# Transformer block: multi-head attention followed by a top-k mixture of experts

A Trainium2 kernel in raw Bass, and a series of changes to it. Each change is traced through the code, then its result is given.

The kernel runs in raw Bass with one instruction stream per engine and counting semaphores between them. `attention_stage` goes over 8 batches of 1024 tokens: the tensor engine computes scores, value products and small `job` matmuls, the Scalar engine takes exponentials, the Vector engine does maxima, splits and normalization statistics, and the Pool normalizes and adds the residual. `expert_stage` goes over 16 groups of 512 tokens and runs 16 routed experts and one shared expert on each, with a second normalization and residual at the end. The sync engine issues the DMAs; single buffers such as `x_res`, `attn_out` and `y` are reused for every half batch or group, and counts on `x1_ready`, `x1_stored`, `out_ready` and `out_stored` say when each is free or full. In the passing kernel these four semaphores start with one opening increment, so that the first waits are met.

## The inputs

The reference program's inputs, by name, type and shape:

~~~text
L0_attn_query: float32 [8, 1024, 256]
L0_attn_mask: int32 [2, 512]
L0_attn_q_w: float32 [256, 256]
L0_attn_q_b: float32 [256]
L0_attn_k_w: float32 [256, 256]
L0_attn_k_b: float32 [256]
L0_attn_v_w: float32 [256, 256]
L0_attn_v_b: float32 [256]
L0_attn_out_w: float32 [256, 256]
L0_attn_out_b: float32 [256]
L0_ffn_gate_w: float32 [16, 256]
L0_ffn_w_gate: float32 [16, 256, 128]
L0_ffn_w_up: float32 [16, 256, 128]
L0_ffn_w_down: float32 [16, 128, 256]
L0_ffn_sw_gate: float32 [256, 128]
L0_ffn_sw_up: float32 [256, 128]
L0_ffn_sw_down: float32 [128, 256]
~~~

## The kernel

This version passes the check below. Parts that the changes do not touch are left out, as marked.

~~~python
import concourse.bass as bass
from concourse import mybir
from contextlib import ExitStack
BATCHES, SEQ, D = 8, 1024, 256
HEADS = 16
DH = D // HEADS
CH = 128
CHUNKS = SEQ // CH
HALF = SEQ // 2
HC = HALF // CH
KD = D // 128
QUADS = HEADS // 4
STEPS = 2 * QUADS
UNITS = STEPS * CHUNKS
VW = DH + 1
EXPERTS, HID, TOPK = 16, 128, 8
ALL_E = EXPERTS + 1
TOKENS = BATCHES * SEQ
GROUP = 512
GROUPS = TOKENS // GROUP
EPS = 1e-5
RSQRT_SEED = 0x5F3759DF
# ... lines 23 to 25 left out
ALU = mybir.AluOpType
ACT = mybir.ActivationFunctionType
AX_X = mybir.AxisListType.X
PARTS = [(0, 0), (1, 0), (0, 1)]
JOBS = {
# ... lines 31 to 41 left out
PER_BATCH = {"XT": 4, "QK": 8, "V": 4, "SH": 8, "OT": 8, "CT": 4, "OP": 4}
def wait_apart(engine, semaphore, value, passed):
    engine.wait_ge(semaphore, value)
    engine.sem_inc(passed, 1)
def attention_stage(nc, x, x1, wq, wk, wv, wo, biases, ob, ident_dram):
# ... lines 47 to 49 left out
    with ctx:
        def sb(name, shape, dt=F32):
            return ctx.enter_context(nc.sbuf_tensor(name, shape, dt))
        def pb(name, shape):
            return ctx.enter_context(nc.psum_tensor(name, shape, F32))
        def sem(name):
            return ctx.enter_context(nc.semaphore(name))
# ... lines 57 to 123 left out
        job_hi = {k: sem(f"{k}_hi") for k in ("XT", "QK", "CT")}
        def nth(kind, B, i):
            return B * PER_BATCH[kind] + (i + 1)
        STACK_INC = 16 * 28
        block = ctx.enter_context(nc.Block())
        @block.sync
        def _(sp):
# ... lines 131 to 135 left out
            for i in range(2):
                sp.dma_start(out_bias[:, i, :], ob.partition_broadcast(128)).then_inc(const_loaded, 16)
            def load_x(B):
                sp.dma_start(x_in[:, :, :], xv[:, bass.ds(B * CHUNKS, CHUNKS), :]).then_inc(x_loaded, 16)
            def load_stack(B, q, first):
                sp.wait_ge(job_read["QK"], nth("QK", B, 7))
                if not first:
                    sp.wait_ge(st_ready, 2 * (UNITS * (B - 1) + 16 * (q + 1)))
                for j in range(4):
                    h = 4 * q + j
                    src = slice(DH * (h % 8), DH * (h % 8) + DH)
                    m, base = h // 8, 64 * (j % 2)
                    Q, K = q_stack[q][j // 2], k_stack[q][j // 2]
                    for dst, rows, part in ((Q, 0, compact["q"][0]), (Q, 16, compact["q"][1]), (Q, 48, compact["q"][0]),
                                            (K, 0, compact["k"][0]), (K, 16, compact["k"][0]), (K, 48, compact["k"][1])):
                        sp.dma_start(dst[base + rows:base + rows + DH, :].bitcast(F32),
                                     part[src, m, :].bitcast(F32)).then_inc(stack_loaded[q], 16)
                    sp.dma_start(Q[base + 32:base + 33, :].bitcast(F32),
                                 Q[base + 33:base + 34, :].bitcast(F32)).then_inc(stack_loaded[q], 16)
            def load_shift(B, s):
                q, f = (s // 2) % QUADS, s % 2
                sp.wait_ge(job_read["SH"], nth("SH", B, s))
                for j in range(4):
                    row = 64 * (j % 2) + 32
                    sp.dma_start(q_stack[q][j // 2][row:row + 1, f * HALF:(f + 1) * HALF].bitcast(F32),
                                 shift_row[f][HC * j:HC * (j + 1), :].bitcast(F32)).then_inc(shift_loaded, 16)
            def load_residual(B, f):
                wait_apart(sp, x1_stored, 16 * (2 * B + f + 1), passed["sp"])
                sp.dma_start(x_res[:, :, :], xv[:, bass.ds(B * CHUNKS + f * HC, HC), :]).then_inc(res_loaded, 16)
            def store_x1(B, f):
                wait_apart(sp, x1_ready, 2 * B + f + 2, passed["sp"])
                sp.dma_start(x1v[:, bass.ds(B * CHUNKS + f * HC, HC), :], x_res[:, :, :]).then_inc(x1_stored, 16)
            sp.sem_inc(x1_stored, 16)
            for q in range(3):
                sp.wait_ge(stacks_set, 5 * (q + 1))
                load_stack(0, q, True)
            load_shift(0, 0)
            def batch(b, first, last):
                if first:
                    sp.wait_ge(stacks_set, 5 * QUADS)
                load_stack(b, 3, first)
                if not first:
                    load_residual(b - 1, 0)
                if not last:
                    wait_apart(sp, job_ready["XT"], nth("XT", b, 3), passed["sp"])
                    load_x(b + 1)
                load_shift(b, 1)
                if not first:
                    store_x1(b - 1, 0)
                    load_residual(b - 1, 1)
                load_shift(b, 2)
                if not first:
                    store_x1(b - 1, 1)
                load_shift(b, 3)
                load_shift(b, 4)
                load_shift(b, 5)
                if not last:
                    load_stack(b + 1, 0, False)
                    load_stack(b + 1, 1, False)
                load_shift(b, 6)
                load_shift(b, 7)
                if not last:
                    load_stack(b + 1, 2, False)
                    load_shift(b, 8)
            batch(0, True, False)
            with sp.Fori(1, BATCHES - 1) as b:
                batch(b, False, False)
            batch(BATCHES - 1, False, True)
            load_residual(BATCHES - 1, 0)
            store_x1(BATCHES - 1, 0)
            load_residual(BATCHES - 1, 1)
            store_x1(BATCHES - 1, 1)
            sp.wait_ge(x1_stored, 16 * (2 * BATCHES + 1))
        @block.tensor
        def _(pe):
            mm = nc.tensor.matmul
            before = []
            def st(U, s, kc, new_step):
                q, f = s // 2, s % 2
# ... lines 215 to 235 left out
            def pv(U, S, s, kc):
# ... lines 237 to 240 left out
                for j in range(4):
                    last = mm(o_bank[32 * j:32 * j + 32, :], v_quad[q][:, kc, VW * j:VW * j + 32],
                              probs[0 if kc % 2 == 0 else 1][:, j, :], start=(kc == 0), stop=(kc == CHUNKS - 1))
                last.then_inc(pv_done, 1)
            def job(kind, B, i):
                if before:
                    k0, B0, i0 = before.pop()
                    pe.wait_ge(job_read[k0], nth(k0, B0, i0))
                before.append((kind, B, i))
                if kind == "XT":
# ... lines 251 to 255 left out
                elif kind == "QK":
                    half, n, m = i // 4, "qk"[i // 2 % 2], i % 2
                    pe.wait_ge(job_read["XT"], nth("XT", B, 2 * half + 1))
                    steps = [(k, a, w) for k in range(KD) for a, w in PARTS]
                    for t, (k, a, w) in enumerate(steps):
                        last = mm(job_bank[:, :], w_parts[n][w][:, k, m * 128:(m + 1) * 128],
                                  xT[a][:, k, half * HALF:(half + 1) * HALF], start=(t == 0), stop=(t == len(steps) - 1))
                elif kind == "V":
                    pe.wait_ge(job_read["XT"], nth("XT", B, 3))
                    steps = [(k, a, w) for k in range(KD) for a, w in PARTS]
                    for c in (2 * i, 2 * i + 1):
# ... lines 267 to 307 left out
            def batch(b, first, last):
                if not first:
                    before.clear()
                    before.append(("OT", b - 1, 6))
                for u in range(UNITS):
                    s, kc = u // CHUNKS, u % CHUNKS
                    U, S = UNITS * b + u, STEPS * b + s
                    maxima = s + 2 < STEPS or not last
                    if kc == 0 and s % 2 == 0:
                        if maxima:
                            B2 = b if s < 6 else b + 1
                            pe.wait_ge(stack_loaded[(s // 2 + 1) % QUADS], STACK_INC * (B2 + 1))
                        pe.wait_ge(v_copied, QUADS * b + s // 2 + 1)
                    if u + 1 < UNITS:
                        st(U + 1, (u + 1) // CHUNKS, (u + 1) % CHUNKS, S + 1 if kc == CHUNKS - 1 else None)
                    elif not last:
                        st(U + 1, 0, 0, S + 1)
                    if maxima:
                        smax(S + 2, (s + 2) % STEPS, kc, 0)
                    pv(U, S, s, kc)
                    if u in JOBS:
                        kind, off, i = JOBS[u]
                        if not (off == -1 and first or off == 1 and last or last and kind == "SH" and i == STEPS):
                            job(kind, b + off, i)
                    if maxima:
                        smax(S + 2, (s + 2) % STEPS, kc, 1)
# ... lines 334 to 347 left out
        def _(act):
            def job(kind, B, i):
                act.wait_ge(job_ready[kind], nth(kind, B, i))
                if kind == "XT":
                    half, k = i // 2, i % 2
                    if not (isinstance(B, int) and B == 0):
                        act.wait_ge(job_ready["V"], nth("V", B - 1, 3))
                    nc.scalar.activation(xT[0][:, k, half * HALF:(half + 1) * HALF], job_bank[:, :],
                                         ACT.Identity).then_inc(job_hi["XT"], 1)
# ... lines 357 to 362 left out
                elif kind == "V":
                    if i == 0 and not (isinstance(B, int) and B == 0):
                        act.wait_ge(v_copied, QUADS * B)
                    nc.scalar.activation(v_stage[:, 2 * i:2 * i + 2, :, 0:DH],
                                         job_bank[:, :].rearrange("p (c h d) -> p c h d", c=2, h=HEADS),
                                         ACT.Copy).then_inc(job_read["V"], 1)
                elif kind == "CT":
                    k = i % 2
                    nc.scalar.activation(cT[0][:, k, :], job_bank[:, :], ACT.Identity,
                                         bias=bias[:, 2, k:k + 1]).then_inc(job_hi["CT"], 1)
            act.wait_ge(weights_split, 9)
            act.wait_ge(bias_set, 2)
            act.wait_ge(ones_set, 1)
            for i in range(4):
                job("XT", 0, i)
# ... lines 378 to 381 left out
            def store_o(S):
                act.wait_ge(pv_done, CHUNKS * S)
                if not (isinstance(S, int) and S == 1):
                    act.wait_ge(job_ready["OT"], S - 1)
                nc.scalar.activation(o_sb[:, :], o_bank[:, :], ACT.Copy).then_inc(o_stored, 1)
            def batch(b, first, last):
                for u in range(UNITS):
                    s, kc = u // CHUNKS, u % CHUNKS
                    U, S = UNITS * b + u, STEPS * b + s
                    for p in range(2):
                        act.wait_ge(st_ready, 2 * U + p + 1)
                        if p == 0 and not (first and u < 2):
                            act.wait_ge(pv_done, U - 1)
                        nc.scalar.activation(probs[kc % 2][:, 2 * p:2 * p + 2, :], st_bank[p][:, :, :],
                                             ACT.Exp).then_inc(exp_done, 1)
                    if kc == 0 and not (first and s == 0):
                        store_o(S)
                    if u - 1 in JOBS:
                        kind, off, i = JOBS[u - 1]
                        if kind in ("XT", "QK", "V", "CT") and not (off == -1 and first or off == 1 and last):
                            job(kind, b + off, i)
# ... lines 403 to 410 left out
        def _(dve):
            v = nc.vector
            LN_X = CHUNKS + 12
            LN_A = HC + 12
# ... lines 415 to 435 left out
            def ln_x_aggr(B, c):
                wait_apart(dve, ln_x_chain, LN_X * B + c + 1, passed["dve"])
                v.bn_aggr(mv_x[:, c, :], stats[:, c, :]).then_inc(mean_x_ready, 1)
# ... lines 439 to 442 left out
            def ln_a_stats(B, i):
                f, h = i // 2, i % 2
                H = 2 * B + f
# ... lines 446 to 450 left out
            def ln_a_rstd(B, f, n):
                H = 2 * B + f
# ... lines 453 to 463 left out
            def combine_maxima(S, f):
                dve.wait_ge(smax_read, 32 * (S + 1))
                if not (isinstance(S, int) and S == 0):
                    dve.wait_ge(job_ready["SH"], S)
                v.tensor_tensor(row_max[:, :], score_max[f][:, :, 0], score_max[f][:, :, 1],
                                ALU.max).then_inc(row_max_ready, 1)
            def job(kind, B, i):
                if kind in ("XT", "QK", "CT"):
                    dve.wait_ge(job_hi[kind], nth(kind, B, i))
                    if kind == "XT":
                        half, k = i // 2, i % 2
                        at = (slice(None), k, slice(half * HALF, (half + 1) * HALF))
                        v.tensor_tensor(xT[1][at], job_bank[:, :], xT[0][at].bitcast(F32),
                                        ALU.subtract).then_inc(job_read[kind], 1)
                    else:
                        if kind == "QK":
# ... lines 480 to 485 left out
                        v.scalar_tensor_tensor(lo, job_bank[:, :], col, hi.bitcast(F32), ALU.add,
                                               ALU.subtract).then_inc(job_read[kind], 1)
                    return
                if kind == "V":
                    return
                dve.wait_ge(job_ready[kind], nth(kind, B, i))
                if kind == "SH":
                    f = i % 2
                    S = STEPS * B + i
                    if not (isinstance(S, int) and S < 2):
                        dve.wait_ge(shift_loaded, 64 * (S - 1))
                    v.tensor_scalar(shift_row[f][:, :], job_bank[0:4 * HC, 0:CH], -1.0, None,
                                    ALU.mult).then_inc(job_read["SH"], 1)
                elif kind == "OT":
                    q, f = i // 2, i % 2
                    S = STEPS * B + i
                    o4 = job_bank[:, :].rearrange("p (c j w) -> p c j w", c=HC, j=4)
                    v.reciprocal(recip[:, :, :, :], o4[:, :, :, DH:DH + 1]).then_inc(recip_ready, 1)
                    if q == 0 and not (isinstance(B, int) and B == 0):
                        dve.wait_ge(job_ready["CT"], nth("CT", B - 1, 2 * f + 1))
                    dve.wait_ge(recip_ready, S + 1)
                    v.tensor_tensor(ctx_tok[f][:, :, 64 * q:64 * q + 64].rearrange("p c (j w) -> p c j w", j=4),
                                    o4[:, :, :, 0:DH], recip[:, :, :, :].to_broadcast([128, HC, 4, DH]),
                                    ALU.mult).then_inc(job_read["OT"], 1)
                else:
                    f, h = i // 2, i % 2
                    if h == 0:
                        dve.wait_ge(x1_ready, 2 * B + f + 1)
                    v.tensor_tensor(attn_out[:, 2 * h:2 * h + 2, :], job_bank[:, :].rearrange("p (c d) -> p c d", c=2),
                                    out_bias[:, :, :], ALU.add).then_inc(job_read["OP"], 1)
                    dve.wait_ge(job_read["OP"], nth("OP", B, i))
                    ln_a_stats(B, i)
            v.memset(v_stage[:, :, :, :], 1.0).then_inc(ones_set, 1)
            for c in range(CHUNKS):
# ... lines 520 to 548 left out
            def batch(b, first, last):
                for u in range(UNITS):
                    s, kc = u // CHUNKS, u % CHUNKS
                    S = STEPS * b + s
                    maxima = s + 2 < STEPS or not last
                    if kc == 0 and not (last and s == STEPS - 1):
                        combine_maxima(S + 1, (s + 1) % 2)
                    if u - 1 in JOBS:
                        kind, off, i = JOBS[u - 1]
                        if not (off == -1 and first or off == 1 and last or last and kind == "SH" and i == STEPS):
                            job(kind, b + off, i)
                    if maxima:
                        reduce(S + 2, (s + 2) % STEPS, kc, 0)
                    if not last and 1 <= u <= 8:
                        ln_x_stats(b + 1, u - 1)
                    if not first and (6 <= u <= 8 or 12 <= u <= 14):
                        for n in range(2):
                            ln_a_rstd(b - 1, int(u >= 12), 4 * ((u - 6) % 6) + n)
                    if maxima:
                        reduce(S + 2, (s + 2) % STEPS, kc, 1)
                    if not last and 1 <= u <= 8:
                        ln_x_aggr(b + 1, u - 1)
                    if not first and (6 <= u <= 8 or 12 <= u <= 14):
                        for n in range(2, 4):
                            ln_a_rstd(b - 1, int(u >= 12), 4 * ((u - 6) % 6) + n)
                    if not last and 9 <= u <= 11:
                        for n in range(4):
                            ln_x_rstd(b + 1, 4 * (u - 9) + n)
# ... lines 577 to 589 left out
        def _(pool):
            g = nc.gpsimd
            def set_stacks(q):
                g.memset(v_quad[q][:, :, :], 1.0).then_inc(stacks_set, 1)
                for p in range(2):
                    g.memset(q_stack[q][p][:, :].bitcast(F32), 0.0).then_inc(stacks_set, 1)
                    g.memset(k_stack[q][p][:, :].bitcast(F32), 1.0).then_inc(stacks_set, 1)
            def norm_x(B):
                wait_apart(pool, ln_x_chain, (CHUNKS + 12) * (B + 1), passed["pool"])
                for c in range(CHUNKS):
                    g.tensor_scalar(x_in[:, c, :], x_in[:, c, :], mv_x[:, c, 0:1], rstd_x[:, c:c + 1],
                                    ALU.subtract, ALU.mult).then_inc(x_normed, 1)
            def copy_v(B, q, first):
                wait_apart(pool, job_read["V"], nth("V", B, 3), passed["pool"])
                if not first:
                    wait_apart(pool, pv_done, UNITS * (B - 1) + 16 * (q + 1), passed["pool"])
                g.tensor_copy(v_quad[q][:, :, 0:4 * VW].rearrange("p c (h w) -> p c h w", h=4),
                              v_stage[:, :, 4 * q:4 * q + 4, :]).then_inc(v_copied, 1)
            def residual(B, f):
                H = 2 * B + f
                wait_apart(pool, ln_a_chain, (HC + 12) * (H + 1), passed["pool"])
                for c in range(HC):
                    g.tensor_scalar(attn_out[:, c, :], attn_out[:, c, :], mv_a[:, c, 0:1], rstd_a[:, c:c + 1],
                                    ALU.subtract, ALU.mult).then_inc(pool_chain, 1)
                wait_apart(pool, res_loaded, 16 * (H + 1), passed["pool"])
                wait_apart(pool, pool_chain, HC * (H + 1), passed["pool"])
                g.tensor_tensor(x_res[:, :, :], attn_out[:, :, :], x_res[:, :, :], ALU.add).then_inc(x1_ready, 1)
            pool.sem_inc(x1_ready, 1)
            set_stacks(0)
            norm_x(0)
            for q in range(1, QUADS):
                set_stacks(q)
            wait_apart(pool, stacks_set, 5 * QUADS, passed["pool"])
            for q in range(3):
                copy_v(0, q, True)
            def batch(b, first, last):
                copy_v(b, 3, first)
                if not first:
                    residual(b - 1, 0)
                if not last:
                    norm_x(b + 1)
                if not first:
                    residual(b - 1, 1)
                if not last:
                    for q in range(3):
                        copy_v(b + 1, q, False)
            batch(0, True, False)
            with pool.Fori(1, BATCHES - 1) as b:
                batch(b, False, False)
            batch(BATCHES - 1, False, True)
            residual(BATCHES - 1, 0)
            residual(BATCHES - 1, 1)
def expert_stage(nc, x1, out, comb_dram, gate_w, w_gate, w_up, w_down, sw_gate, sw_up, sw_down, ident_dram):
    x1v = x1.rearrange("(n p) d -> p n d", p=CH)
    outv = out.rearrange("(n p) d -> p n d", p=CH)
    GC = GROUP // CH
    WC = 3 * D
    ctx = ExitStack()
    with ctx:
        def sb(name, shape, dt=F32):
            return ctx.enter_context(nc.sbuf_tensor(name, shape, dt))
        def pb(name, shape):
            return ctx.enter_context(nc.psum_tensor(name, shape, F32))
        def sem(name):
            return ctx.enter_context(nc.semaphore(name))
# ... lines 655 to 685 left out
        h = [[sb(f"h_hi{i}", [128, GROUP], F32R), sb(f"h_lo{i}", [128, GROUP], F32R)] for i in range(2)]
        y = sb("y", [128, GC, D])
        g_bank = [pb(f"g_bank{i}", [128, GROUP]) for i in range(2)]
        u_bank = [pb(f"u_bank{i}", [128, GROUP]) for i in range(2)]
        y_bank = pb("y_bank", [128, GC, D])
        job_bank = pb("f_job_bank", [128, 512])
        names = """f_const_loaded w_hi_ready w_split gate_ready gate_chain gate_sq_ready gT_ready gT_hi gT_read
            f_x_loaded f_x_normed ln_chain f_mean_ready xT_ready xT_hi_ready xT_read sq_ready norm_chain
            lg_ready lg_read tanh_ready route_chain cbT_ready cbT_read comb_stored
            gu_ready silu_done gated_done h_done h_hi_done h_ready down_done y_stored y_chain y_mean_ready
            y_normed f_res_loaded out_ready out_stored""".split()
        S = {n: sem(n) for n in names}
        w_loaded = [sem(f"w_loaded{i}") for i in range(2)]
        cb_loaded = [sem(f"cb_loaded{i}") for i in range(4)]
        passed = {e: sem(f"f_passed_{e}") for e in ("dve", "pool", "sp")}
        block = ctx.enter_context(nc.Block())
        INTERLEAVE = 4
        LN = GC + 12
        ROUTE = 1 + 2 * GC + 4
        @block.sync
        def _(sp):
            def load_w(e):
                if e >= 2:
                    sp.wait_ge(S["w_split"], e - 1)
                if e < EXPERTS:
                    parts = (w_gate[e], w_up[e], w_down[e])
                else:
                    parts = (sw_gate, sw_up, sw_down)
                r = w_raw[e % 2]
                sp.dma_start(r[:, 0:D].rearrange("p (k h) -> p k h", k=KD),
                             parts[0].rearrange("(k p) h -> p k h", p=128)).then_inc(w_loaded[e % 2], 16)
                sp.dma_start(r[:, D:2 * D].rearrange("p (k h) -> p k h", k=KD),
                             parts[1].rearrange("(k p) h -> p k h", p=128)).then_inc(w_loaded[e % 2], 16)
                sp.dma_start(r[:, 2 * D:3 * D], parts[2]).then_inc(w_loaded[e % 2], 16)
            def load_x(g):
                sp.dma_start(x_in[:, :, :], x1v[:, bass.ds(g * GC, GC), :]).then_inc(S["f_x_loaded"], 16)
            def store_comb(g):
                wait_apart(sp, S["cbT_read"], g + 1, passed["sp"])
                sp.dma_start(comb_dram[:, bass.ds(g * GROUP, GROUP)], combT[:, :]).then_inc(S["comb_stored"], 16)
            def load_cb(g, e):
                if e == 0:
                    wait_apart(sp, S["comb_stored"], 16 * (g + 1), passed["sp"])
                n = EXPERTS * g + e
                if not (isinstance(n, int) and n < 4):
                    wait_apart(sp, S["h_done"], n - 3, passed["sp"])
                sp.dma_start(cb[e % 4][:, :],
                             comb_dram[e, bass.ds(g * GROUP, GROUP)].partition_broadcast(128)).then_inc(cb_loaded[e % 4], 16)
            def load_res(g):
                wait_apart(sp, S["out_stored"], 16 * (g + 1), passed["sp"])
                sp.dma_start(x_res[:, :, :], x1v[:, bass.ds(g * GC, GC), :]).then_inc(S["f_res_loaded"], 16)
            def store_out(g):
                wait_apart(sp, S["out_ready"], g + 2, passed["sp"])
                sp.dma_start(outv[:, bass.ds(g * GC, GC), :], x_res[:, :, :]).then_inc(S["out_stored"], 16)
            sp.sem_inc(S["out_stored"], 16)
            load_x(0)
            sp.dma_start(ident[:, :], ident_dram).then_inc(S["f_const_loaded"], 16)
            sp.dma_start(gate_raw[:, :], gate_w).then_inc(S["f_const_loaded"], 16)
            for e in range(INTERLEAVE):
                load_w(e)
            sp.wait_ge(S["xT_ready"], KD)
            load_x(1)
            store_comb(0)
            def group(g, first, last):
                for e in range(EXPERTS):
                    load_cb(g, e)
                    if first and e + INTERLEAVE < ALL_E:
                        load_w(e + INTERLEAVE)
                    if e == 1 and not first:
                        load_res(g - 1)
                    if e == 8 and not last:
                        wait_apart(sp, S["xT_ready"], KD * (g + 2), passed["sp"])
                        if isinstance(g, int):
                            if g + 2 < GROUPS:
                                load_x(g + 2)
                        else:
                            load_x(g + 2)
                    if e == 12 and not first:
                        store_out(g - 1)
                if not last:
                    store_comb(g + 1)
# ... lines 766 to 768 left out
                group(g + 1, False, False)
            group(GROUPS - 3, False, False)
            group(GROUPS - 2, False, False)
            group(GROUPS - 1, False, True)
            load_res(GROUPS - 1)
            store_out(GROUPS - 1)
            sp.wait_ge(S["out_stored"], 16 * (GROUPS + 1))
        @block.tensor
        def _(pe):
            mm = nc.tensor.matmul
            before = []
            READ = {"XT": "xT_read", "LG": "lg_read", "CB": "cbT_read", "GT": "gT_read"}
            NTH = {"XT": KD, "LG": 1, "CB": 1, "GT": KD}
# ... lines 782 to 792 left out
            def lg(g, par):
                take_bank("LG", g, 0)
                pe.wait_ge(S["xT_read"], KD * (g + 1))
                if isinstance(g, int) and g == 0:
                    pe.wait_ge(S["gT_read"], KD)
                steps = [(k, a, b) for k in range(KD) for a, b in PARTS]
                for c in range(GC):
                    for t, (k, a, b) in enumerate(steps):
                        last = mm(job_bank[:, c * EXPERTS:(c + 1) * EXPERTS], xT[par][a][:, k, c * CH:(c + 1) * CH],
                                  gT[b][:, k, :], start=(t == 0), stop=(t == len(steps) - 1))
                last.then_inc(S["lg_ready"], 1)
            def cbt(g):
                take_bank("CB", g, 0)
                pe.wait_ge(S["route_chain"], ROUTE * (g + 1))
                for c in range(GC):
                    last = nc.tensor.transpose(job_bank[0:EXPERTS, c * CH:(c + 1) * CH], comb[:, c, :], ident[:, :])
                last.then_inc(S["cbT_ready"], 1)
            def gu(g, par, e, first):
                n = ALL_E * g + e
                if first:
                    pe.wait_ge(S["w_split"], e + 1)
                if e == 0:
                    pe.wait_ge(S["xT_read"], KD * (g + 1))
# ... lines 816 to 824 left out
            def down(g, par, e):
# ... lines 826 to 835 left out
                last.then_inc(S["down_done"], 1)
            pe.wait_ge(S["f_const_loaded"], 32)
            for k in range(KD):
                take_bank("GT", 0, k)
                pe.wait_ge(S["gate_ready"], 1)
                nc.tensor.transpose(job_bank[:, 0:EXPERTS], gate_unit[:, k * 128:(k + 1) * 128],
                                    ident[0:EXPERTS, 0:EXPERTS]).then_inc(S["gT_ready"], 1)
            for k in range(KD):
                xt(0, 0, k)
# ... lines 845 to 848 left out
            def group(g, par, first, last):
                if not first:
                    before.clear()
                    before.append(("CB", g, 0))
                for e in range(ALL_E):
                    if e + 2 < ALL_E:
                        gu(g, par, e + 2, first)
                    elif not last:
                        gu(g + 1, 1 - par, e + 2 - ALL_E, False)
                    if not last and e in (5, 6):
                        xt(g + 1, 1 - par, e - 5)
                    if not last and e == 8:
                        lg(g + 1, 1 - par)
                    down(g, par, e)
                    if not last and e == 14:
                        cbt(g + 1)
# ... lines 865 to 869 left out
            group(GROUPS - 2, 0, False, False)
            group(GROUPS - 1, 1, False, True)
        @block.scalar
        def _(act):
            a_ = nc.scalar.activation
            def split_hi(e):
                act.wait_ge(w_loaded[e % 2], 48 * (e // 2 + 1))
                a_(w[0][:, e, :], w_raw[e % 2][:, :], ACT.Copy).then_inc(S["w_hi_ready"], 1)
            def xt_hi(g, par, k):
                act.wait_ge(S["xT_ready"], KD * g + k + 1)
                if not (isinstance(g, int) and g < 2):
                    act.wait_ge(S["gu_ready"], ALL_E * (g - 1))
                a_(xT[par][0][:, k, :], job_bank[:, :], ACT.Identity).then_inc(S["xT_hi_ready"], 1)
# ... lines 883 to 890 left out
            def tanh(g):
                act.wait_ge(S["lg_read"], g + 1)
                if not (isinstance(g, int) and g == 0):
                    act.wait_ge(S["route_chain"], ROUTE * g)
                a_(scores[:, :, :], logits[:, :, :], ACT.Tanh, scale=0.5).then_inc(S["tanh_ready"], 1)
            def silu(g, par, e):
                n = ALL_E * g + e
# ... lines 898 to 908 left out
                if not (isinstance(n, int) and n < 2):
                    act.wait_ge(S["down_done"], n - 1)
                i = (e + par) % 2
                a_(h[i][0][:, :], h32[i][:, :], ACT.Copy).then_inc(S["h_hi_done"], 1)
            def store_y(g):
                act.wait_ge(S["down_done"], ALL_E * (g + 1))
                act.wait_ge(S["out_ready"], g + 1)
                for i in range(2):
                    a_(y[:, 2 * i:2 * i + 2, :], y_bank[:, 2 * i:2 * i + 2, :], ACT.Copy).then_inc(S["y_stored"], 1)
            act.wait_ge(S["f_const_loaded"], 32)
            a_(gate_sq[:, :], gate_raw[:, :], ACT.Square, accum_out=gate_n[:, 0:1]).then_inc(S["gate_sq_ready"], 1)
            for c in range(GC):
                squares(0, c)
            for k in range(KD):
                act.wait_ge(S["gT_ready"], k + 1)
                a_(gT[0][:, k, :], job_bank[:, 0:EXPERTS], ACT.Identity).then_inc(S["gT_hi"], 1)
            for k in range(KD):
                xt_hi(0, 0, k)
# ... lines 927 to 929 left out
            def group(g, par, first, last):
                for e in range(ALL_E):
                    silu(g, par, e)
                    if e > 0:
                        h_hi(g, par, e - 1)
                    elif not first:
                        h_hi(g - 1, 1 - par, ALL_E - 1)
                    if e == 2 and not first:
                        store_y(g - 1)
                    if first and e + INTERLEAVE < ALL_E:
                        split_hi(e + INTERLEAVE)
                    if not last:
                        if e in (5, 6):
                            squares(g + 1, 2 * (e - 5))
                            squares(g + 1, 2 * (e - 5) + 1)
                        if e in (6, 7):
                            xt_hi(g + 1, 1 - par, e - 6)
                        if e == 11:
                            tanh(g + 1)
# ... lines 949 to 958 left out
        def _(dve):
            v = nc.vector
            def split_lo(e):
                dve.wait_ge(S["w_hi_ready"], e + 1)
                v.tensor_tensor(w[1][:, e, :], w_raw[e % 2][:, :], w[0][:, e, :].bitcast(F32),
                                ALU.subtract).then_inc(S["w_split"], 1)
            def rsqrt_step(n, dst, var_, source, guard, tmp, chain, base):
                dve.wait_ge(chain, base + n)
# ... lines 967 to 993 left out
            def norm_step(g, n):
                if n == 0:
                    dve.wait_ge(S["sq_ready"], GC * (g + 1))
                    if not (isinstance(g, int) and g == 0):
                        dve.wait_ge(S["lg_read"], g)
                rsqrt_step(n, rnorm[:, :, 0], n2[:, :], n2[:, :], (1e-24, ALU.max), newton_n[:, :],
                           S["norm_chain"], 12 * g)
# ... lines 1001 to 1004 left out
            def scale_logits(g):
                dve.wait_ge(S["lg_ready"], g + 1)
                dve.wait_ge(S["norm_chain"], 12 * (g + 1))
                if not (isinstance(g, int) and g == 0):
                    dve.wait_ge(S["tanh_ready"], g)
                v.tensor_tensor(logits[:, :, :], job_bank[:, 0:GC * EXPERTS].rearrange("p (c e) -> p c e", c=GC),
                                rnorm[:, :, :].to_broadcast([128, GC, EXPERTS]), ALU.mult).then_inc(S["lg_read"], 1)
            def route_step(g, n):
                chain, base = S["route_chain"], ROUTE * g
                if n == 0:
                    dve.wait_ge(S["tanh_ready"], g + 1)
                if n:
                    wait_apart(dve, chain, base + n, passed["dve"])
                if n == 0:
                    ins = v.tensor_scalar(scores[:, :, :], scores[:, :, :], 0.5, 0.5, ALU.mult, ALU.add)
# ... lines 1020 to 1030 left out
                elif n == 12:
                    if not (isinstance(g, int) and g == 0):
                        dve.wait_ge(S["cbT_ready"], g)
                    ins = v.tensor_tensor(comb[:, :, :], chosen[:, :, :],
                                          total[:, :, :].to_broadcast([128, GC, EXPERTS]), ALU.mult)
                ins.then_inc(chain, 1)
            def cbt_copy(g):
                dve.wait_ge(S["cbT_ready"], g + 1)
                if not (isinstance(g, int) and g == 0):
                    dve.wait_ge(S["comb_stored"], 16 * g)
                v.tensor_copy(combT[:, :], job_bank[0:EXPERTS, :]).then_inc(S["cbT_read"], 1)
            def gate(g, par, e):
                n = ALL_E * g + e
# ... lines 1044 to 1046 left out
                    dve.wait_ge(S["h_ready"], n - 1)
                if e < EXPERTS:
                    if not (isinstance(n, int) and n == 0):
                        dve.wait_ge(S["h_done"], EXPERTS * g + e)
                    v.tensor_tensor(gated[:, :], gate_act[i][:, :], u_bank[i][:, :], ALU.mult).then_inc(S["gated_done"], 1)
                    dve.wait_ge(S["gated_done"], n + 1)
                    dve.wait_ge(cb_loaded[e % 4], 16 * (EXPERTS // 4 * g + e // 4 + 1))
                    v.tensor_tensor(h32[i][:, :], gated[:, :], cb[e % 4][:, :], ALU.mult).then_inc(S["h_done"], 1)
                else:
                    v.tensor_tensor(h32[i][:, :], gate_act[i][:, :], u_bank[i][:, :], ALU.mult).then_inc(S["gated_done"], 1)
            def h_lo(g, par, e):
                n = ALL_E * g + e
                i = (e + par) % 2
# ... lines 1060 to 1062 left out
            def y_stats(g):
# ... lines 1064 to 1066 left out
                for c in range(GC):
                    wait_apart(dve, S["y_chain"], LN * g + c + 1, passed["dve"])
                    v.bn_aggr(mv_y[:, c, :], stats_y[:, c, :]).then_inc(S["y_mean_ready"], 1)
            def y_rstd(g, n):
# ... lines 1071 to 1075 left out
            for n in range(12):
                ln_rstd(0, n)
            dve.wait_ge(S["gate_sq_ready"], 1)
            for n in range(12):
                rsqrt_step(n, gate_n[:, 1:2], gate_n[:, 0:1], gate_n[:, 0:1], (1e-24, ALU.max), gate_n[:, 2:3],
                           S["gate_chain"], 0)
            dve.wait_ge(S["gate_chain"], 12)
            v.tensor_scalar(gate_unit[:, :], gate_raw[:, :], gate_n[:, 1:2], None, ALU.mult).then_inc(S["gate_ready"], 1)
            for k in range(KD):
                dve.wait_ge(S["gT_hi"], k + 1)
                v.tensor_tensor(gT[1][:, k, :], job_bank[:, 0:EXPERTS], gT[0][:, k, :].bitcast(F32),
                                ALU.subtract).then_inc(S["gT_read"], 1)
            for n in range(12):
                norm_step(0, n)
# ... lines 1090 to 1097 left out
            def group(g, par, first, last):
                for e in range(ALL_E):
                    gate(g, par, e)
                    if e > 0:
                        h_lo(g, par, e - 1)
                    elif not first:
                        h_lo(g - 1, 1 - par, ALL_E - 1)
                    if first and e + INTERLEAVE < ALL_E:
                        split_lo(e + INTERLEAVE)
                    if not last:
                        if e == 0:
                            ln_stats(g + 1, False)
                        if e in (1, 2, 3):
                            for n in range(4):
                                ln_rstd(g + 1, 4 * (e - 1) + n)
                        if e in (6, 7):
                            xt_lo(g + 1, 1 - par, e - 6)
                        if e in (7, 8, 9):
                            for n in range(4):
                                norm_step(g + 1, 4 * (e - 7) + n)
                        if e == 10:
                            scale_logits(g + 1)
                        if e in (11, 12, 13):
                            for n in range(5 * (e - 11), min(5 * (e - 10), ROUTE)):
                                route_step(g + 1, n)
                        if e == 15:
                            cbt_copy(g + 1)
                    if not first:
                        if e == 4:
                            y_stats(g - 1)
                        if e in (4, 5, 6):
                            for n in range(4):
                                y_rstd(g - 1, 4 * (e - 4) + n)
# ... lines 1131 to 1142 left out
        def _(pool):
            gp = nc.gpsimd
            def norm_x(g):
                wait_apart(pool, S["ln_chain"], LN * (g + 1), passed["pool"])
                for c in range(GC):
                    gp.tensor_scalar(x_in[:, c, :], x_in[:, c, :], mv[:, c, 0:1], rstd[:, c:c + 1],
                                     ALU.subtract, ALU.mult).then_inc(S["f_x_normed"], 1)
            def finish(g):
                wait_apart(pool, S["y_chain"], LN * (g + 1), passed["pool"])
                for c in range(GC):
                    gp.tensor_scalar(y[:, c, :], y[:, c, :], mv_y[:, c, 0:1], rstd_y[:, c:c + 1],
                                     ALU.subtract, ALU.mult).then_inc(S["y_normed"], 1)
                wait_apart(pool, S["f_res_loaded"], 16 * (g + 1), passed["pool"])
                wait_apart(pool, S["y_normed"], GC * (g + 1), passed["pool"])
                gp.tensor_tensor(x_res[:, :, :], y[:, :, :], x_res[:, :, :], ALU.add).then_inc(S["out_ready"], 1)
            pool.sem_inc(S["out_ready"], 1)
            norm_x(0)
            def group(g, first, last):
                if not last:
                    norm_x(g + 1)
                if not first:
                    finish(g - 1)
            group(0, True, False)
            with pool.Fori(1, GROUPS - 1) as g:
                group(g, False, False)
            group(GROUPS - 1, False, True)
            finish(GROUPS - 1)
def kernel(**inputs):
# ... lines 1171 to 1185 left out
    t = {n: nc.dram_tensor(f"in_{n}", v.shape, mybir.dt.from_np(v.dtype), kind="ExternalInput").ap() for n, v in laid.items()}
    out = nc.dram_tensor("out", (TOKENS, D), F32, kind="ExternalOutput").ap()
    x1 = nc.dram_tensor("x1", (TOKENS, D), F32).ap()
    comb_dram = nc.dram_tensor("comb_dram", (EXPERTS, TOKENS), F32).ap()
# ... lines 1190 to 1195 left out
~~~

## The check

Each version is built for the chip and then run in the instruction-level simulator with its race detector on. The run must end, and the outputs must be finite and agree with the reference within bounds. A version can fail by a data race (a PSUM bank conflict among them), a semaphore race, a deadlock, NaN or inf, wrong values, a read of memory that it has not written, or a refusal by the build. The simulator fills memory that was never written with NaN and refuses most reads of bytes that still belong to an earlier tile.

## Change 1, to the kernel above

~~~diff
--- before.py
+++ after.py
@@ -509,8 +509,8 @@
                                     ALU.mult).then_inc(job_read["OT"], 1)
                 else:
                     f, h = i // 2, i % 2
-                    if h == 0:
-                        dve.wait_ge(x1_ready, 2 * B + f + 1)
+                    if h == 0 and not (isinstance(B, int) and B == 0 and f == 0):
+                        dve.wait_ge(x1_ready, 2 * B + f)
                     v.tensor_tensor(attn_out[:, 2 * h:2 * h + 2, :], job_bank[:, :].rearrange("p (c d) -> p c d", c=2),
                                     out_bias[:, :, :], ALU.add).then_inc(job_read["OP"], 1)
                     dve.wait_ge(job_read["OP"], nth("OP", B, i))
~~~

The `OP` job on the Vector engine now waits for `x1_ready` at `2 * B + f` in place of `2 * B + f + 1`, with a guard that skips the wait where `B` is the Python integer 0 and `f` is 0. Two things are to be checked: whether `residual` has finished with the preceding half's `attn_out` before the `OP` job overwrites it, and whether the first `OP` job of batch 0 can write `attn_out` without a wait.

`pool.sem_inc(x1_ready, 1)` stays in the Pool block. With H = 2 * B + f, `x1_ready` therefore stands at H + 2 once `residual` of half H has done its `g.tensor_tensor`. The changed wait asks for H, which the opening increment and halves 0 to H - 2 supply; for H = 1 the opening increment alone is enough.

`attn_out` is one buffer of HC = 4 chunks. `residual` of half H - 1 reads every chunk with `g.tensor_scalar`, while the `OP` job of half H with h = 0 writes `attn_out[:, 0:2, :]`. The Pool starts on `ln_a_chain` >= 16 * H, a count of half H - 1's own statistics, so this wait does not order it with half H's write. For H = 1, say, the Vector engine may fill chunks 0 and 1 with half H before the Pool reads half H - 1 there.

The first `OP` job of batch 0 used to wait for 1, met before any `residual`, so skipping it, or asking for a computed zero where `B` is a loop value, drops no order that mattered. The data race on `attn_out` comes from the later halves.

Verdict: it fails with a data race.

Result: the version failed with a data race.

~~~text
RaceCondition: Single-core race (core 0)
READ(attn_out) without proper synchronization with prior op WRITE(attn_out) which is DVE instruction #528, but this READ is only synchronized with DVE instructions through #527.
Prior Instruction I-9443 : DVE TensorTensor wait:S[x1_ready]>=R[DVE_tmp_9316] out=[dt.float32@attn_out_set:[[1024, 128], [1, 512]]] in=[dt.float32@job_bank_set:[[512, 128], [1, 512]], dt.float32@out_bias_set:[[512, 128], [1, 512]]] op=AluOpType.add  update:S[OP_read]++1
[cut]
~~~

## Change 2, to the kernel above

~~~diff
--- before.py
+++ after.py
@@ -772,7 +772,7 @@
             group(GROUPS - 1, False, True)
             load_res(GROUPS - 1)
             store_out(GROUPS - 1)
-            sp.wait_ge(S["out_stored"], 16 * (GROUPS + 1))
+            sp.wait_ge(S["out_stored"], 16 * GROUPS)
         @block.tensor
         def _(pe):
             mm = nc.tensor.matmul
~~~

The last wait of the sync engine in `expert_stage` asks for `16 * GROUPS` on `out_stored` in place of `16 * (GROUPS + 1)`. Two things are to be checked: whether that count, with the opening `sp.sem_inc(S["out_stored"], 16)` included, covers the DMA of the last `store_out`, and whether no increment of `out_stored` is still outstanding when the block ends.

GROUPS is 8192 / 512 = 16. `out_stored` receives 16 from `sp.sem_inc(S["out_stored"], 16)` and 16 from the DMA of each of the 16 `store_out` calls, so its final value is 16 + 256 = 272. The new closing wait asks for 256, which is the opening increment and 15 stores. The store of group 15 is the one it leaves out.

The lines just before show that the wait orders nothing new. `load_res(GROUPS - 1)` already waits on the same queue for `16 * (g + 1)` = 256, and only then does `store_out(GROUPS - 1)` issue its DMA. When the closing wait is reached the count is already 256, so it passes at once, whatever the last DMA has done.

That DMA's increments, from 256 to 272, can thus still be outstanding when the block ends. The Trainium skill's DMA page says that only the full increment means all data landed, so the rows of `outv` for the last group are not known to be written either.

Verdict: it fails with a semaphore race.

Result: the version failed with a semaphore race.

~~~text
SemaphoreRace: The program ends on core 0 but no engine of the core is ordered after these semaphore increments. Wait for each on core 0 before the program ends (a plain Pool drain also waits for Pool's own DMAs):
  semaphore $187 out_stored: SP (I-12198) (incremented it to 272)
~~~

## Change 3, to the kernel above

~~~diff
--- before.py
+++ after.py
@@ -160,12 +160,12 @@
                     sp.dma_start(q_stack[q][j // 2][row:row + 1, f * HALF:(f + 1) * HALF].bitcast(F32),
                                  shift_row[f][HC * j:HC * (j + 1), :].bitcast(F32)).then_inc(shift_loaded, 16)
             def load_residual(B, f):
-                wait_apart(sp, x1_stored, 16 * (2 * B + f + 1), passed["sp"])
+                if not (isinstance(B, int) and B == 0 and f == 0):
+                    wait_apart(sp, x1_stored, 16 * (2 * B + f), passed["sp"])
                 sp.dma_start(x_res[:, :, :], xv[:, bass.ds(B * CHUNKS + f * HC, HC), :]).then_inc(res_loaded, 16)
             def store_x1(B, f):
-                wait_apart(sp, x1_ready, 2 * B + f + 2, passed["sp"])
+                wait_apart(sp, x1_ready, 2 * B + f + 1, passed["sp"])
                 sp.dma_start(x1v[:, bass.ds(B * CHUNKS + f * HC, HC), :], x_res[:, :, :]).then_inc(x1_stored, 16)
-            sp.sem_inc(x1_stored, 16)
             for q in range(3):
                 sp.wait_ge(stacks_set, 5 * (q + 1))
                 load_stack(0, q, True)
@@ -205,7 +205,7 @@
             store_x1(BATCHES - 1, 0)
             load_residual(BATCHES - 1, 1)
             store_x1(BATCHES - 1, 1)
-            sp.wait_ge(x1_stored, 16 * (2 * BATCHES + 1))
+            sp.wait_ge(x1_stored, 16 * 2 * BATCHES)
         @block.tensor
         def _(pe):
             mm = nc.tensor.matmul
@@ -509,8 +509,8 @@
                                     ALU.mult).then_inc(job_read["OT"], 1)
                 else:
                     f, h = i // 2, i % 2
-                    if h == 0:
-                        dve.wait_ge(x1_ready, 2 * B + f + 1)
+                    if h == 0 and not (isinstance(B, int) and B == 0 and f == 0):
+                        dve.wait_ge(x1_ready, 2 * B + f)
                     v.tensor_tensor(attn_out[:, 2 * h:2 * h + 2, :], job_bank[:, :].rearrange("p (c d) -> p c d", c=2),
                                     out_bias[:, :, :], ALU.add).then_inc(job_read["OP"], 1)
                     dve.wait_ge(job_read["OP"], nth("OP", B, i))
@@ -614,7 +614,6 @@
                 wait_apart(pool, res_loaded, 16 * (H + 1), passed["pool"])
                 wait_apart(pool, pool_chain, HC * (H + 1), passed["pool"])
                 g.tensor_tensor(x_res[:, :, :], attn_out[:, :, :], x_res[:, :, :], ALU.add).then_inc(x1_ready, 1)
-            pool.sem_inc(x1_ready, 1)
             set_stacks(0)
             norm_x(0)
             for q in range(1, QUADS):
@@ -731,12 +730,12 @@
                 sp.dma_start(cb[e % 4][:, :],
                              comb_dram[e, bass.ds(g * GROUP, GROUP)].partition_broadcast(128)).then_inc(cb_loaded[e % 4], 16)
             def load_res(g):
-                wait_apart(sp, S["out_stored"], 16 * (g + 1), passed["sp"])
+                if not (isinstance(g, int) and g == 0):
+                    wait_apart(sp, S["out_stored"], 16 * g, passed["sp"])
                 sp.dma_start(x_res[:, :, :], x1v[:, bass.ds(g * GC, GC), :]).then_inc(S["f_res_loaded"], 16)
             def store_out(g):
-                wait_apart(sp, S["out_ready"], g + 2, passed["sp"])
+                wait_apart(sp, S["out_ready"], g + 1, passed["sp"])
                 sp.dma_start(outv[:, bass.ds(g * GC, GC), :], x_res[:, :, :]).then_inc(S["out_stored"], 16)
-            sp.sem_inc(S["out_stored"], 16)
             load_x(0)
             sp.dma_start(ident[:, :], ident_dram).then_inc(S["f_const_loaded"], 16)
             sp.dma_start(gate_raw[:, :], gate_w).then_inc(S["f_const_loaded"], 16)
@@ -772,7 +771,7 @@
             group(GROUPS - 1, False, True)
             load_res(GROUPS - 1)
             store_out(GROUPS - 1)
-            sp.wait_ge(S["out_stored"], 16 * (GROUPS + 1))
+            sp.wait_ge(S["out_stored"], 16 * GROUPS)
         @block.tensor
         def _(pe):
             mm = nc.tensor.matmul
@@ -912,7 +911,8 @@
                 a_(h[i][0][:, :], h32[i][:, :], ACT.Copy).then_inc(S["h_hi_done"], 1)
             def store_y(g):
                 act.wait_ge(S["down_done"], ALL_E * (g + 1))
-                act.wait_ge(S["out_ready"], g + 1)
+                if not (isinstance(g, int) and g == 0):
+                    act.wait_ge(S["out_ready"], g)
                 for i in range(2):
                     a_(y[:, 2 * i:2 * i + 2, :], y_bank[:, 2 * i:2 * i + 2, :], ACT.Copy).then_inc(S["y_stored"], 1)
             act.wait_ge(S["f_const_loaded"], 32)
@@ -1155,7 +1155,6 @@
                 wait_apart(pool, S["f_res_loaded"], 16 * (g + 1), passed["pool"])
                 wait_apart(pool, S["y_normed"], GC * (g + 1), passed["pool"])
                 gp.tensor_tensor(x_res[:, :, :], y[:, :, :], x_res[:, :, :], ALU.add).then_inc(S["out_ready"], 1)
-            pool.sem_inc(S["out_ready"], 1)
             norm_x(0)
             def group(g, first, last):
                 if not last:
~~~

The opening increments of `x1_stored`, `x1_ready`, `out_stored` and `out_ready` are removed, and waits on these semaphores are lowered by one step, with guards that skip some of them at a first use whose index is a Python integer. Two things are to be checked: whether every wait on the four semaphores matches its new count, and whether a loop's first pass, where `load_residual` waits for a computed zero, needs no earlier store to be finished.

With H = 2 * B + f, `residual` of half H now leaves `x1_ready` at H + 1. `store_x1` waits for H + 1, its own half, and the `OP` job waits for H, the preceding half's last use of `attn_out`. Store H leaves `x1_stored` at 16 * (H + 1); `load_residual` waits for 16 * H, so store H - 1 has read `x_res`, and the closing wait asks for 16 * 2 * 8 = 256, all 16 stores. In the expert stage `finish(g)` gives `out_ready` g + 1. `store_out` waits for g + 1, `store_y` for g, which frees `y` after `finish(g - 1)`. `load_res` waits for 16 * g and the end for 256.

`batch(0, True, False)` guards `load_residual` with `if not first`, so the first call is `load_residual(b - 1, 0)` at b = 1, waiting for 0. It is the first load into `x_res`, and `store_x1(b - 1, 0)` follows it on the same queue, so no store exists that could still be reading. Loads and stores then alternate, each store finished before the next load, so counts never mix two stores.

Verdict: it passes the check.

Result: the version passed the check.
